# A change to a kernel

A Trainium2 kernel in raw Bass. Each change is traced through the code before it is run; then its result is given, and at the end why.

## The inputs

From the reference program:

~~~python
kernel_name = 'mk_metaformer_d2_conv_nhwc256_8b7306'
~~~

The reference program's inputs, by name, type and shape:

~~~text
x: float32 [8, 32, 32, 256]
L0_conv_Wq: float32 [256, 256]
L0_conv_Wk: float32 [256, 256]
L0_conv_Wv: float32 [256, 256]
L0_conv_Wo: float32 [256, 256]
L0_conv_ln_g: float32 [32]
L0_conv_ln_b: float32 [32]
L0_ffn_W_gat: float32 [256, 16]
L0_ffn_att_src: float32 [4, 4]
L0_ffn_att_dst: float32 [4, 4]
L0_ffn_b_gat: float32 [16]
L0_ffn_ln_gamma: float32 [16]
L0_ffn_ln_beta: float32 [16]
L0_ffn_W1: float32 [4, 256, 512]
L0_ffn_b1: float32 [4, 512]
L0_ffn_W2: float32 [4, 512, 256]
L0_ffn_b2: float32 [4, 256]
L0_ffn_edge_index: int32 [2, 1048576]
L1_conv_rhs: float32 [3, 3, 256, 256]
L1_ffn_W_gat: float32 [256, 16]
L1_ffn_att_src: float32 [4, 4]
L1_ffn_att_dst: float32 [4, 4]
L1_ffn_b_gat: float32 [16]
L1_ffn_ln_gamma: float32 [16]
L1_ffn_ln_beta: float32 [16]
L1_ffn_W1: float32 [4, 256, 512]
L1_ffn_b1: float32 [4, 512]
L1_ffn_W2: float32 [4, 512, 256]
L1_ffn_b2: float32 [4, 256]
L1_ffn_edge_index: int32 [2, 1048576]
~~~

## The kernel

This version passes the check below. Parts that the changes do not touch are left out, as marked.

~~~python
import numpy as np
import concourse.bass as bass
from concourse import mybir
from concourse.alu_op_type import AluOpType as ALU
from contextlib import ExitStack
F32 = mybir.dt.float32
BF16, F16 = mybir.dt.bfloat16, mybir.dt.float16
I32 = mybir.dt.int32
U32 = mybir.dt.uint32
ACT = mybir.ActivationFunctionType
AX = mybir.AxisListType
B, N1, N2, C = 8, 32, 32, 256
L = N1 * N2
M = B * L
P = 128
TPB = L // P
NT = M // P
KK = C // P
H, KD = 8, C // 8
HPQ = P // KD
HALF = 512
MROW = (2 * N1 - 4) * N2
class Semaphores:
    def __init__(self, nc, ctx):
        self.nc, self.own = nc, []
        ctx.callback(self.clear)
    def new(self, name):
        self.own.append(self.nc.alloc_semaphore(name))
# ... lines 29 to 45 left out
def bank_pairs():
    order = []
# ... lines 48 to 78 left out
def attention_layer(nc, x_in, x_out, w, qcos_t, qsin_t, cos_t, sin_t, decay_t, ln_g, ln_b, ident_in, blk_in, sel_in):
    with ExitStack() as ctx:
        def sb(name, shape, dt=F32):
            return ctx.enter_context(nc.sbuf_tensor("at_" + name, shape, dt))
        semaphores = Semaphores(nc, ctx)
        def sem(name):
            return semaphores.new("at_" + name)
# ... lines 86 to 127 left out
        s_x, s_xr, s_out, s_turn, s_go, s_go_p = (sem(k) for k in ("x", "xr", "out", "turn", "go", "go_p"))
# ... lines 129 to 151 left out
        def _(sp):
            def rows(ap, b, it):
# ... lines 154 to 319 left out
        def _(dve):
            def turn(b, it=None):
                at, slot, free, drained, main, head, tail = counting(b, it)
                def weigh(n):
                    hq, qn, kb = quad(n // 2)
                    h = HPQ * hq + 2 * (n % 2)
                    first = (N1 - 4 + (N1 // 2) * qn - 4 * kb) * N2
# ... lines 327 to 341 left out
                def rotate(what, hq, i):
                    done = 4 + 4 * (1 - hq) + i
                    cols = slice(HALF * (i % 2), HALF * (i % 2) + HALF)
# ... lines 345 to 351 left out
                def normalise(i):
                    dve.wait_ge(s_tr, at(2, 2) if b < B else 2 * B)
                    dve.wait_ge(s_bc, at(2, i - 1))
                    cols = slice(HALF * i, HALF * i + HALF)
# ... lines 356 to 380 left out
                def invert(half):
                    if half == 0:
                        dve.wait_ge(s_ring[slot("var", 3)], drained("var", 3))
                    cols = slice(HALF // 2 * half, HALF // 2 * half + HALF // 2)
# ... lines 385 to 422 left out
        def _(pe):
            def turn(b, it=None):
                at, slot, free, drained, main, head, tail = counting(b, it)
                def scores(u):
# ... lines 427 to 429 left out
                    for p in range(2):
                        n = 2 * u + p
                        pe.wait_ge(s_ring[slot("s", n)], free("s", n))
                        for jj in range(2):
                            rows = slice(KD * (2 * p + jj), KD * (2 * p + jj) + KD)
# ... lines 435 to 484 left out
                for u in range(NQ):
# ... lines 486 to 495 left out
                    if tail and u == SPREAD:
                        pe.wait_ge(s_rsd, at(2, 0))
                        for i in range(2):
                            pe.wait_ge(s_ring[slot("bc", i)], free("bc", i))
                            for jj in range(2):
                                rows = slice(KD * (2 * jj + i), KD * (2 * jj + i) + KD)
# ... lines 502 to 547 left out
def attention_constants():
    half = (1.0 / 10000.0 ** np.linspace(0.0, 1.0, KD // 2).astype(np.float32)).astype(np.float32)
# ... lines 550 to 561 left out
    part = np.arange(P)
# ... lines 563 to 571 left out
GH, GE = 4, 4
GF = GH * GE
HSW = GF + GH
SUMW = GH + GF
ROWW = GH + SUMW
NE = 1048576
EC = NE // P
ECH = 512
HIST = 32
LSEG = 512
LROUNDS = 3
LC = EC // LSEG * 8
# ... lines 584 to 590 stand in the diff
CHUNKS0 = ROUNDS0 * (RC // 32)
CHUNKS1 = CHUNKS0 + len(LATE_CHUNKS)
CODE_BASE = 0x04000000
JT = 168
IDX = 12
LIST0 = 160
# ... lines 597 to 607 stand in the diff
HID = 512
MB = HID // P
PAIRS = GE * NBLK
DIRECT = 8
PRE_PAIRS = PAIRS - 24
LOOPED = PAIRS - PRE_PAIRS - DIRECT
# ... lines 614 to 628 stand in the diff
            return semaphores.new(f"{tag}_s_{name}")
        def tensors(stack):
            def sb(name, shape, dt=F32):
                return stack.enter_context(nc.sbuf_tensor(f"{tag}_{name}", shape, dt))
            return sb
        sb = tensors(ctx)
        ident = sb("ident", [P, P])
        first = sb("first", [P, P])
        above = sb("above", [P, P], F16)
        not_above = sb("not_above", [P, P], F16)
# ... lines 639 to 645 stand in the diff
        vec = sb("vec", [P, 3, GF])
        hs = sb("hs", [P, NT, HSW])
        ad = sb("ad", [P, NT, GH])
# ... lines 649 to 676 left out
        sb = tensors(ctx)
        bits = sb("bits", [P, JT], I32)
# ... lines 679 to 681 left out
        one = sb("one", [P, 3, RANK, P], F16)
# ... lines 683 to 686 left out
        sent = sb("sent", [P, 2, RANK, 2 * JT], F16)
        with ExitStack() as el:
# ... lines 689 to 710 left out
            mv = sb("mv", [P, MTT, 2])
            ve = sb("ve", [P, MTT])
# ... lines 713 to 719 stand in the diff
                one_lo = sb("one_lo", [P, 2, HIST, P], BF16)
                one_hi = sb("one_hi", [P, 2, HIST, NT], BF16)
        with ExitStack() as em:
            sb = tensors(em)
# ... lines 724 to 730 left out
            rows = sb("rows", [P, JT, ROWW])
            pay = sb("pay", [P, GF, JT])
            tail = ExitStack()
            yb = tail.enter_context(nc.sbuf_tensor(f"{tag}_yb", [P, 3, GE * MTT, C], F32))
            xo = tail.enter_context(nc.sbuf_tensor(f"{tag}_xo", [P, 3, MTT, C], F32))
# ... lines 736 to 762 stand in the diff
        spare = pay[:, :, :].rearrange("p k j -> p (k j)")
# ... lines 764 to 766 left out
        def bank(name):
            return ctx.enter_context(nc.psum_tensor(f"{tag}_{name}", [P, 512], F32))
        ps_u = [bank(f"pu{i}") for i in range(2)]
        ps_d = [bank(f"pd{i}") for i in range(2)]
# ... lines 771 to 777 stand in the diff
        table = ps_r[1][:, 0:2 * JT]
        s_const, s_mem, s_none, s_vec, s_turn, s_go, s_pgo = (
            sem(k) for k in ("const", "mem", "none", "vec", "turn", "go", "pgo"))
        s_x, s_edges, s_tT = ([sem(f"{k}{i}") for i in range(2)] for k in ("x", "edges", "tT"))
        s_ve, s_sd, s_xn, s_tr, s_xnT, s_h, s_hsb, s_hs, s_free = (
            sem(k) for k in ("ve", "sd", "xn", "tr", "xnT", "h", "hsb", "hs", "free"))
        s_tot, s_top, s_one, s_hist, s_round, s_loop, s_own, s_all, s_nums, s_m8, s_more, s_list0 = (
            sem(k) for k in ("tot", "top", "one", "hist", "round", "loop", "own", "all", "nums", "m8", "more", "list0"))
        s_m128, s_rest, s_wx = sem("m128"), sem("rest"), sem("wx")
        s_w = sem("w")
        s_t = [sem("t0"), sem("t1")]
        s_y = [sem(f"y{k}") for k in range(YB)]
        s_up, s_act, s_down, s_ev, s_open, s_fill = (sem(k) for k in ("up", "act", "down", "ev", "open", "fill"))
        s_nwin, s_slots, s_src, s_rout, s_found, s_end, s_again, s_last = (
            sem(k) for k in ("nwin", "slots", "src", "rout", "found", "end", "again", "last"))
        s_e0, s_p0, s_xm, s_xe, s_ym, s_ye, s_m, s_next, s_var, s_rstd, s_dif, s_ex = (
# ... lines 794 to 799 stand in the diff
        s_out = [sem(f"out{k}") for k in range(3)]
        s_xd, s_outd = sem("xd"), sem("outd")
        s_comb = sem("comb")
        def exchange_semaphores(k, *more_names):
            return {n: sem(f"{k}_{n}") for n in ("one", "rank", "hit", "sent", "prod") + more_names}
# ... lines 805 to 808 left out
        ys_v = ys.rearrange("e m c -> (e m c)").rearrange("(t p x) -> t p x", t=NBLK, p=P)
        STORED = NBLK - BD
        TAIL_ORDER = [d for i in range(DIRECT) for d in [("direct", i)] + [
# ... lines 812 to 817 stand in the diff
        block = ctx.enter_context(nc.Block())
        @block.sync
        def _(sp):
            def block_x(b):
                sp.dma_start(xt[:, b % 2, :, :], x_in[MT * b:MT * b + MT, :].rearrange("(t p) c -> p t c", p=P)).then_inc(s_x[b % 2], 16)
# ... lines 823 to 839 left out
            sp.dma_start(w1[:, :, :, :], w["w1"]).then_inc(s_w, 16)
# ... lines 841 to 846 stand in the diff
                sp.wait_ge(s_free, b - 1)
                block_edges(b)
            sp.wait_ge(s_hs, 16 * NBLK)
            sp.dma_start(last[:, :], hs_rows[M - 1:M, :].to_broadcast([P, HSW])).then_inc(s_last, 16)
            sp.wait_ge(s_list0, 1)
            sp.dma_start(more[:, 0:LIST0], list0[:, :]).then_inc(s_more, 16)
# ... lines 853 to 856 left out
            with sp.Fori(0, n_a) as i:
                sp.wait_ge(s_m8, i + 1)
                sp.sem_inc(s_turn, 1)
                sp.dma_start(more[:, bass.ds(i * 8 + LIST0, 8)], m8[:, :].bitcast(I32)).then_inc(s_more, 16)
                sp.wait_ge(s_more, i * 16 + 32)
                sp.sem_inc(s_turn, 1)
            with sp.Fori(0, n_b) as i:
                sp.wait_ge(s_m128, i + 1)
                sp.sem_inc(s_turn, 1)
                sp.dma_start(more[:, bass.ds(n_a * 8 + i * LC + LIST0, LC)], m128[:, :].bitcast(I32)).then_inc(s_rest, 16)
                sp.wait_ge(s_rest, i * 16 + 16)
                sp.sem_inc(s_turn, 1)
            sp.dma_start(more[:, bass.ds(n_a * 8 + n_b * LC + LIST0, 16)], zeros[:, 0:16]).then_inc(s_more, 16)
            sp.wait_ge(s_more, n_a * 16 + 32)
            sp.sem_inc(s_turn, 1)
            def unit_loads(x, n, first_unit):
                with sp.Fori(0, n) as i:
                    sp.wait_ge(x["list"], i + 1)
                    sp.sem_inc(s_turn, 1)
                    sp.dma_start(lu[:, :], more[:, bass.ds(i * IDX + first_unit * IDX, IDX)]).then_inc(x["sel"], 16)
            n_u = sp.value_load(n_unit[0:1, 0:1], min_val=1, max_val=MAXUNIT - UNITS0)
            unit_loads(xu, n_u, UNITS0)
            sp.wait_ge(s_nwin, 1)
            n = sp.value_load(n_win[0:1, 0:1], min_val=1, max_val=MAXWIN)
# ... lines 881 to 886 stand in the diff
                sp.sem_inc(s_turn, 1)
                sp.dma_start(found_v, rows[:, :, :].rearrange("p j c -> p (j c)")).then_inc(s_found, 16)
                sp.sem_inc(s_end, 1)
                sp.wait_ge(s_again, m + 1)
                sp.sem_inc(s_turn, 1)
            sp.wait_ge(s_found, n * 16)
            sp.sem_inc(s_turn, 1)
            for k in range(YB):
                sp.wait_ge(s_y[k], 16 * ((PRE_PAIRS + YB - 1 - k) // YB))
            for d in range(BD):
                at = slice(MT * (STORED + d), MT * (STORED + d) + MT)
                sp.dma_start(xd[:, d, :, :], x_in[at, :].rearrange("(t p) c -> p t c", p=P)).then_inc(s_xd, 16)
            for t in range(STORED):
                b = t % 3
                if t == BP:
                    for k in range(YB):
                        sp.wait_ge(s_y[k], n * (16 * LOOPED // YB) + 16 * ((PRE_PAIRS + YB - 1 - k) // YB))
                        sp.sem_inc(s_turn, 1)
# ... lines 905 to 907 left out
                sp.dma_start(xo[:, b, :, :], x_in[at, :].rearrange("(t p) c -> p t c", p=P)).then_inc(s_tail[b], 16)
                sp.dma_start(yb[:, b, :, :].rearrange("p r c -> p (r c)"), ys_v[t, :, :]).then_inc(s_tail[b], 16)
        @block.gpsimd
        def _(pool):
            pool.memset(none[:, 0:GH], -1e30)
            pool.memset(none[:, GH:ROWW], 0.0)
# ... lines 914 to 919 stand in the diff
                pool.dma_start(hs_rows[MT * b:MT * b + MT, :].rearrange("(t p) c -> p t c", p=P),
                               hs[:, MTT * b:MTT * b + MTT, :]).then_inc(s_hs, 16)
            pool.wait_ge(s_tot, 1)
            pool.partition_all_reduce(top2[:, :], tot[:, :], P, bass.bass_isa.ReduceOp.max).then_inc(s_top, 1)
            pool.wait_ge(s_own, 1)
# ... lines 925 to 935 stand in the diff
                        pool.wait_ge(s_gat[k], m * landed(JT, GROUP, k) + 16 * GROUP * before)
                        pool.sem_inc(s_pgo, 1)
                    pool.indirect_dma_start(g[:, j, :], None, hs_rows[:, :],
                                            bass.IndirectOffsetOnAxis(ap=i_src[:, j:j + 1].bitcast(U32), axis=0)).then_inc(s_gat[k], 16)
                pool.wait_ge(s_found, m * 16 + 16)
                pool.sem_inc(s_pgo, 1)
                for c in range(NT):
                    k, before = c // FOUND_GROUP % ABREAST, c // FOUND_GROUP // ABREAST
                    if c % FOUND_GROUP == 0 and before:
# ... lines 945 to 951 stand in the diff
            for i, (kind, t) in enumerate(TAIL_ORDER):
                if kind == "stored":
                    pool.wait_ge(s_comb, i + 1)
                    pool.dma_start(x_out[MT * t:MT * t + MT, :].rearrange("(t p) c -> p t c", p=P), xo[:, t % 3, :, :]).then_inc(s_out[t % 3], 16)
                elif t % GE == GE - 1:
                    pool.wait_ge(s_comb, i + 1)
                    at = slice(MT * (STORED + t // GE), MT * (STORED + t // GE) + MT)
                    pool.dma_start(x_out[at, :].rearrange("(t p) c -> p t c", p=P), xd[:, t // GE, :, :]).then_inc(s_outd, 16)
# ... lines 960 to 963 left out
        def _(pe):
            at = [0]
            def wait(s, m, each, const):
                if m is None:
                    pe.wait_ge(s, const)
                elif m is LAST:
                    pe.wait_ge(s, n * each + (const - each))
                    pe.sem_inc(s_turn, 1)
                else:
                    pe.wait_ge(s, m * each + const)
                    pe.sem_inc(s_turn, 1)
            def up(k, q, m):
# ... lines 976 to 981 left out
                if 4 * k + q >= 2:
                    wait(s_act, m, 4 * LOOPED, 4 * k + q - 1)
# ... lines 984 to 987 left out
            def down(k, r, m):
                if r == 0:
                    wait(s_act, m, 4 * LOOPED, 4 * k + 4)
# ... lines 991 to 998 left out
            def experts(n, begin, end, m=None):
                for z in range(at[0], at[0] + n):
                    k, q = begin + z // 4, z % 4
                    if k < end:
                        up(k, q, m)
                    if begin < k <= end:
                        down(k - 1, q, m)
                at[0] += n
# ... lines 1007 to 1081 left out
            def unit_products(x, n):
                each = IDX // RANK
                with pe.Fori(0, n) as i:
                    for h in range(each):
                        pe.wait_ge(x["one"], i * each + (h + 1))
                        pe.sem_inc(s_turn, 1)
                        begin(h).then_inc(x["rank"], 1)
                        if h >= 1:
                            pe.wait_ge(x["sent"], i * each + h)
                            pe.sem_inc(s_turn, 1)
                            products(h - 1).then_inc(x["prod"], 1)
                        pe.wait_ge(x["hit"], i * each + (h + 1))
                        pe.sem_inc(s_turn, 1)
                        complete(h)
                    pe.wait_ge(x["sent"], i * each + each)
                    pe.sem_inc(s_turn, 1)
                    products(each - 1).then_inc(x["prod"], 1)
# ... lines 1099 to 1115 left out
            n = pe.value_load(n_round[0:1, 0:1], min_val=1, max_val=EC // 8)
# ... lines 1117 to 1119 left out
            pre(4 * PRE_PAIRS + 4 - at[0])
            pe.wait_ge(s_nwin, 1)
# ... lines 1122 to 1128 stand in the diff
                pe.matmul(rank, first[:, :], spread(base[:, :], RANK, P), start=True, stop=False, skip_group_check=True)
# ... lines 1130 to 1136 stand in the diff
        def _(act):
            at = [0]
            def wait(s, m, each, const):
                if m is None:
                    act.wait_ge(s, const)
                elif m is LAST:
                    act.wait_ge(s, n * each + (const - each))
                    act.sem_inc(s_go, 1)
                else:
                    act.wait_ge(s, m * each + const)
                    act.sem_inc(s_go, 1)
            def load_tokens(t):
                act.dma_start(tt[:, t % 2, :, :].rearrange("p k l -> p (k l)"),
                              tT[t, :, :, :].rearrange("p k l -> p (k l)")).then_inc(s_t[t % 2], 16)
            def gelu(k, q, m):
                wait(s_up, m, 4 * LOOPED, 4 * k + q + 1)
# ... lines 1153 to 1161 left out
            def evict(k, q, m):
                wait(s_down, m, 2 * LOOPED, 2 * k + q + 1)
                if q == 0 and k >= YB:
                    wait(s_y[k % YB], m, 16 * LOOPED // YB, 16 * (k // YB))
                act.activation(yst[:, k % YB, 2 * q:2 * q + 2, :], ps_d[q][:, :].rearrange("p (r c) -> p r c", c=C),
                               ACT.Copy).then_inc(s_ev, 1)
                if q == 1:
                    wait(s_ev, m, 2 * LOOPED, 2 * k + 2)
# ... lines 1170 to 1172 left out
            def fill(k, q, m):
                if k >= 1:
                    wait(s_ev, m, 2 * LOOPED, 2 * k - 1 + q)
                act.activation(ps_d[q][:, :].rearrange("p (r c) -> p r c", c=C),
                               b2[:, k % GE, :].unsqueeze(1).to_broadcast([P, 2, C]), ACT.Copy).then_inc(s_fill, 1)
            def experts(n, begin, end, m=None):
                for z in range(at[0], at[0] + n):
                    k, q = begin + z // 4, z % 4
                    if k < end:
                        gelu(k, q, m)
                    if begin < k <= end and q % 2 and m is not LAST:
                        evict(k - 1, q // 2, m)
                    if k < end and q % 2:
                        fill(k, q // 2, m)
                at[0] += n
# ... lines 1188 to 1251 left out
        def _(dve):
            steps = [0]
            def then(ins):
                steps[0] += 1
                ins.then_inc(s_vec, 1)
                dve.wait_ge(s_vec, steps[0])
# ... lines 1258 to 1282 left out
            def drain(b):
                dve.wait_ge(s_h, b + 1)
                tiles = slice(MTT * b, MTT * b + MTT)
# ... lines 1286 to 1288 left out
            def scan(c):
                dve.wait_ge(s_edges[c % 2], 32 * (c // 2 + 1))
                s, cols = c % 2, slice(ECH * c, ECH * c + ECH)
# ... lines 1292 to 1314 left out
            for b in range(NBLK):
# ... lines 1316 to 1318 left out
                if b >= 1:
# ... lines 1320 to 1326 stand in the diff
            then(dve.tensor_scalar(fa[:, 0:EC // SEG], segs[:, :], -8.0 * ROUNDS0, 0.0, ALU.add, ALU.max))
            then(dve.tensor_scalar(fa[:, 0:EC // SEG], fa[:, 0:EC // SEG], 8.0 * LATE, None, ALU.min))
            then(dve.tensor_reduce(tot[:, 2:3], fa[:, 0:EC // SEG], AX.X, ALU.add))
            dve.nop().then_inc(s_tot, 1)
            def hot(into, digit, q, n, first, width):
                cols = slice(first, first + width)
# ... lines 1333 to 1335 left out
            def hots(q, first, width):
                hot(one_lo, lo, q, P, first, width)
                hot(one_hi, hi, q, NT, first, width).then_inc(s_one, 1)
# ... lines 1339 to 1424 left out
            def mark(x, h):
                cols = slice(RANK * h, RANK * h + RANK)
                dve.tensor_tensor(one[:, h % 3, :, :], iota_ps.unsqueeze(1).to_broadcast([P, RANK, P]),
                                  pb[:, cols].unsqueeze(2).to_broadcast([P, RANK, P]), ALU.is_equal).then_inc(x["one"], 1)
            def place(x, h, halves, before_rank, free):
# ... lines 1430 to 1434 left out
                cols = slice(RANK * h, RANK * h + RANK)
# ... lines 1436 to 1443 left out
                dve.tensor_tensor(sent[:, h % 2, :, :].rearrange("p c (k a b) -> p c k a b", k=2, b=2),
                                  is_at[:, :, :].rearrange("p c (a b) -> p c a b", b=2).unsqueeze(2).to_broadcast([P, RANK, 2, JT // 2, 2]),
                                  digit[:, cols, :, :].unsqueeze(3).to_broadcast([P, RANK, 2, JT // 2, 2]),
                                  ALU.mult).then_inc(x["sent"], 1)
            def unit_places(x, n):
                each = IDX // RANK
                with dve.Fori(0, n) as i:
                    dve.wait_ge(x["sel"], i * 16 + 16)
                    dve.sem_inc(s_go, 1)
                    dve.wait_ge(x["prod"], i * each + 1)
                    dve.sem_inc(s_go, 1)
# ... lines 1455 to 1457 left out
                    def ranked(h):
                        dve.wait_ge(x["rank"], i * each + (h + 1))
                        dve.sem_inc(s_go, 1)
                    def free(h):
                        dve.wait_ge(x["prod"], i * each + (h + 1))
                        dve.sem_inc(s_go, 1)
# ... lines 1464 to 1469 stand in the diff
                place(xa, h, HALVES0, lambda h: dve.wait_ge(xa["rank"], h + 1), lambda h: dve.wait_ge(xa["prod"], h))
            dve.wait_ge(xa["prod"], HALVES0)
            dve.nop().then_inc(xu["prod"], 1)
# ... lines 1473 to 1484 left out
            def sort():
                then(dve.tensor_copy(low_of[:, :], table[:, JT:2 * JT]))
                then(dve.scalar_tensor_tensor(rawf, table[:, 0:JT], 1024.0, low_of[:, :], ALU.mult, ALU.add))
                for r in range(JT // 8):
                    then(dve.max(orderf[:, 8 * r:8 * r + 8], rawf))
                    if r + 1 < JT // 8:
# ... lines 1491 to 1496 stand in the diff
            dve.wait_ge(s_slots, 1)
            then(dve.tensor_reduce(most[:, :], rank[:, 0, :], AX.X, ALU.max))
            ceiling(windows[:, :], most[:, :], JT, 0.5)
# ... lines 1500 to 1505 stand in the diff
            then(dve.tensor_scalar(n_round[:, 0:1], ia[:, 0:1], 3, None, ALU.logical_shift_right))
# ... lines 1507 to 1538 left out
            then(dve.tensor_tensor(of_last[:, :, :], ad[:, :, :], last[:, GF:HSW].unsqueeze(1).to_broadcast([P, NT, GH]), ALU.add))
# ... lines 1540 to 1542 left out
            then(dve.tensor_copy(state[:, :, GH:SUMW], hs[:, :, 0:GF]))
            n = dve.value_load(n_win[0:1, 0:1], min_val=1, max_val=MAXWIN)
# ... lines 1545 to 1573 stand in the diff
                then(dve.tensor_scalar(done[:, :], done[:, :], 1.0, None, ALU.add))
                then(dve.tensor_scalar(shift[:, :], shift[:, :], -float(JT), None, ALU.add))
                then(dve.tensor_copy(base[:, :], shift[:, 0:1].to_broadcast([P, P])))
                dve.nop().then_inc(xb["prod"], 1)
                dve.nop().then_inc(xb["list"], 1)
                dve.nop().then_inc(s_next, 1)
# ... lines 1580 to 1585 stand in the diff
                flat = [a[:, :, :].rearrange("p h j -> p (h j)") for a in (e, rm, pen)]
                then(dve.tensor_tensor(e[:, :, :], g[:, :, GF:HSW].rearrange("p j h -> p h j"), adj[:, :, :], ALU.add))
                then(dve.tensor_scalar(rm[:, :, :], e[:, :, :], 0.2, None, ALU.mult))
                then(dve.tensor_tensor(e[:, :, :], e[:, :, :], rm[:, :, :], ALU.max))
                then(dve.tensor_tensor_scan(flat[1], flat[2], flat[0], -1e30, ALU.add, ALU.max))
                xm0 = xm[:, 0, :, :].rearrange("p h j -> p (h j)")
                dve.tensor_tensor(xm0[:, 1:GH * JT], flat[1][:, 0:GH * JT - 1], flat[1][:, 1:GH * JT], ALU.subtract)
# ... lines 1593 to 1599 stand in the diff
                then(ins)
                for h in range(GH):
                    dve.tensor_tensor_scan(rows[:, :, GH + h], fac[:, h, :], xe[:, 1, h, :], 0.0, ALU.mult, ALU.add)
                for k in range(GF):
                    ins = dve.tensor_tensor_scan(rows[:, :, 2 * GH + k], fac[:, k // GE, :], pay[:, k, :], 0.0, ALU.mult, ALU.add)
                then(ins)
                dve.wait_ge(s_m, m + 1)
                dve.sem_inc(s_go, 1)
# ... lines 1608 to 1613 left out
                then(dve.tensor_tensor(ym[:, 1, :, :], of_last[:, :, :], top[:, :, :], ALU.subtract))
                dve.tensor_scalar(ym[:, 1, :, :], ym[:, 1, :, :], 0.0, None, ALU.min).then_inc(s_e0, 1)
# ... lines 1616 to 1621 stand in the diff
                then(dve.tensor_tensor(den, den, ye[:, 0, :, :], ALU.mult))
                for h in range(GH):
                    cols = slice(GH + GE * h, GH + GE * h + GE)
                    dve.tensor_tensor(state[:, :, cols], state[:, :, cols], ye[:, 0, :, h:h + 1].to_broadcast([P, NT, GE]), ALU.mult)
                    ins = dve.tensor_tensor(sum2[:, :, cols], last[:, GE * h:GE * h + GE].unsqueeze(1).to_broadcast([P, NT, GE]),
# ... lines 1627 to 1631 left out
                for k in range(ABREAST):
                    dve.wait_ge(s_fnd[k], m * landed(NT, FOUND_GROUP, k) + landed(NT, FOUND_GROUP, k))
                    dve.sem_inc(s_go, 1)
# ... lines 1635 to 1640 left out
                dve.sem_inc(s_go, 1)
                then(dve.tensor_tensor(den, den, ye[:, 0, :, :], ALU.mult))
                then(dve.tensor_tensor(den2, res[:, :, GH:2 * GH], ye[:, 1, :, :], ALU.mult))
                for h in range(GH):
                    cols = slice(GH + GE * h, GH + GE * h + GE)
                    dve.tensor_tensor(state[:, :, cols], state[:, :, cols], ye[:, 0, :, h:h + 1].to_broadcast([P, NT, GE]), ALU.mult)
                    ins = dve.tensor_tensor(sum2[:, :, cols], res[:, :, GH + GH + GE * h:GH + GH + GE * h + GE],
                                            ye[:, 1, :, h:h + 1].to_broadcast([P, NT, GE]), ALU.mult)
                then(ins)
# ... lines 1650 to 1655 stand in the diff
                dve.sem_inc(s_again, 1)
            steps[0] = 0
# ... lines 1658 to 1730 left out
def conv_layer(nc, x_in, x_out, rhs_in, ident_in):
    with ExitStack() as ctx:
        def sb(name, shape, dt=F32):
            return ctx.enter_context(nc.sbuf_tensor(f"cv_{name}", shape, dt))
        semaphores = Semaphores(nc, ctx)
        def sem(name):
            return semaphores.new(f"cv_s_{name}")
# ... lines 1738 to 1811 left out
        def _(act):
            act.wait_ge(s_mem, 2)
            def padded(b):
                s = b % 2
                for t in range(TPB):
# ... lines 1817 to 1820 left out
                    rows = slice(1 + 4 * t, 5 + 4 * t)
# ... lines 1822 to 1831 left out
            def then(ins):
                steps[0] += 1
                ins.then_inc(s_vec, 1)
                dve.wait_ge(s_vec, steps[0])
# ... lines 1836 to 1936 left out
def build(nc, a, out):
    def dram(name, shape, dt=F32):
        return nc.dram_tensor(name, shape, dt).ap()
    x1, x2, x3 = (dram(n, (M, C)) for n in ("x1", "x2", "x3"))
    tT = dram("tT", (NBLK, P, KK, MT))
    ys = dram("ys", (GE, M, C))
# ... lines 1943 to 1953 stand in the diff
    conv_layer(nc, x2, x3, a["rhs"], a["ident"])
    gated_experts(1, x3, out)
def kernel(**inputs):
# ... lines 1957 to 1965 left out
    arrays = {
        "x": np.ascontiguousarray(inputs["x"].reshape(M, C)),
        "w_att": np.ascontiguousarray(np.stack([rows_first(w.T) for w in (wq, wq[swapped], wk, wk[swapped], wv, wo)], axis=1)),
# ... lines 1969 to 1971 left out
        "first": np.ascontiguousarray(np.broadcast_to(np.arange(P)[:, None] == 0, (P, P)).astype(np.float32)),
        "above": np.triu(np.ones((P, P), np.float32), 1).astype(np.float16),
# ... lines 1974 to 1980 stand in the diff
    for layer in range(2):
        f, t = f"L{layer}_ffn_", f"L{layer}_"
# ... lines 1983 to 1985 left out
        arrays[t + "b1"] = np.ascontiguousarray(inputs[f + "b1"].reshape(GE, MB, P).transpose(2, 0, 1))
# ... lines 1987 to 1996 left out
~~~

## The check

Each version is built for the chip and then run in the instruction-level simulator with its race detector on. The run must end, and the outputs must be finite and agree with the reference within bounds. A version can fail by a data race, a semaphore race, a deadlock, NaN or inf, wrong values, a read of memory that it has not written, or a refusal by the build. The simulator fills memory that was never written with NaN and refuses most reads of bytes that still belong to an earlier tile.

## Change 1, to the kernel above

~~~diff
--- before.py
+++ after.py
@@ -584,7 +584,7 @@
 SEG = 256
 RC = EC // SEG * 8
 ROUNDS0 = 4
-ROUNDS1 = 2
+ROUNDS1 = 0
 LATE = 1
 PASSES = 6
 LATE_CHUNKS = (32, 16)
@@ -597,11 +597,11 @@
 UNITS0 = LIST0 // IDX
 RANK = 3
 HALVES0 = UNITS0 * IDX // RANK
+SPOTS = 4
 GROUP = 12
 FOUND_GROUP = 8
 ABREAST = 3
 MORE = 742 * IDX
-LOOK = 42
 MT = 512
 MTT = MT // P
 NBLK = M // MT
@@ -614,15 +614,14 @@
 BP, BL, BD = (n // GE for n in (PRE_PAIRS, LOOPED, DIRECT))
 YB = 2
 PRE_NODES = (0, 0, 0, 1, 1, 1, 2, 2, 2, 2, 2, 2, 2, 2, 2, 2)
-PRE_ROUND = 11
+PRE_ROUND = 14
 PRE_LISTS = 33
-PRE_LATE = 14
+PRE_LATE = 20
 PRE_UNIT = 4
-IN_FRONT = 18
-IN_SCAN = 20
-IN_CLAMPED = 32
-IN_MERGE = 56
-def ffn_layer(nc, tag, x_in, x_out, w, consts, tT, ys, hs_rows, found, more):
+IN_SCAN = 6
+IN_CLAMPED = 12
+IN_MERGE = 36
+def ffn_layer(nc, tag, x_in, x_out, w, consts, tT, ys, hs_rows, found, more, spots):
     with ExitStack() as ctx:
         semaphores = Semaphores(nc, ctx)
         def sem(name):
@@ -639,7 +638,7 @@
         ones = sb("ones", [P, P], F16)
         places = sb("places", [P, JT], F16)
         iota = sb("iota", [P, P], BF16)
-        part = sb("part", [P, 2])
+        part = sb("part", [P, 3])
         wg = sb("wg", [P, KK, GF + 2 * GH])
         a_s = sb("a_s", [P, GF])
         a_d = sb("a_d", [P, GF])
@@ -713,7 +712,23 @@
             sd = sb("sd", [P, MTT])
             rstd = sb("rstd", [P, MTT])
             tmp = sb("tmp", [P, MTT, GF])
-            code = sb("code", [P, EC], I32)
+            with ExitStack() as coded:
+                code = tensors(coded)("code", [P, EC], I32)
+            with ExitStack() as sorted_:
+                sb = tensors(sorted_)
+                g = sb("g", [P, JT, HSW])
+                raw = sb("raw", [P, JT], I32)
+                order = sb("order", [P, JT], I32)
+                i_src = sb("i_src", [P, JT], I32)
+                cf = sb("cf", [P, JT])
+                cb = sb("cb", [P, JT], BF16)
+                keep = sb("keep", [P, 2, JT])
+                ge = sb("ge", [P, NT + 1])
+                has = sb("has", [P, NT])
+                at_row = sb("at_row", [P, 2, NT])
+                i_row = sb("i_row", [P, 2, 2, NT], I32)
+                work = sb("work", [P, NT // 2, JT], BF16)
+                slot_of = sb("slot_of", [P, 2, JT])
             nodes.close()
             with ExitStack() as hots:
                 sb = tensors(hots)
@@ -736,27 +751,19 @@
             xd = tail.enter_context(nc.sbuf_tensor(f"{tag}_xd", [P, BD, MTT, C], F32))
             tail.close()
             res = sb("res", [P, NT, ROWW])
-            cb = sb("cb", [P, JT], BF16)
-            keep = sb("keep", [P, JT])
             pen = sb("pen", [P, GH, JT])
-            work = sb("work", [P, NT, JT], BF16)
-            ge = sb("ge", [P, NT + 1])
-            has = sb("has", [P, NT])
-            at_row = sb("at_row", [P, NT])
-            i_row = sb("i_row", [P, NT], I32)
+            keeps = sb("keeps", [P, GH, JT])
+            own = sb("own", [P, JT, SPOTS])
             adj = sb("adj", [P, GH, JT])
             e = sb("e", [P, GH, JT])
             rm = sb("rm", [P, GH, JT])
             xm = sb("xm", [P, 2, GH, JT])
             xe = sb("xe", [P, 2, GH, JT])
-            fac = sb("fac", [P, GH, JT])
-            g = sb("g", [P, JT, HSW])
-            raw = sb("raw", [P, JT], I32)
-            order = sb("order", [P, JT], I32)
-            i_src = sb("i_src", [P, JT], I32)
-            cf = sb("cf", [P, JT])
-        is_col = work[:, :, :].rearrange("p c j -> p (c j)").rearrange("p (j c) -> p j c", c=NT)
-        prod = pay[:, :, :].rearrange("p k j -> p (k j)")[:, 0:LOOK * NT].rearrange("p (j c) -> p j c", c=NT)
+        spot = pay[:, :, :].rearrange("p k j -> p (k j)").rearrange("p (k j h) -> p k j h", k=SPOTS, h=GH)
+        owned = rows[:, :, :].rearrange("p j c -> p (j c)")[:, 0:SPOTS * JT * GH].rearrange("p (k j h) -> p k j h", k=SPOTS, h=GH)
+        starts = xm[:, 0, :, :]
+        fac = keeps
+        blanks = sent[:, :, :, :].rearrange("p a c j -> p (a c j)").bitcast(F32)[:, JT * GH // 2:JT * GH // 2 + JT * GH]
         tm = new[:, :, :]
         flat_rows = rows[:, :, :].rearrange("p j c -> p (j c)")
         acc, t16 = (flat_rows[:, NT * GF * k:NT * GF * k + NT * GF].rearrange("p (t f) -> p t f", f=GF) for k in range(2))
@@ -771,7 +778,6 @@
         ps_r = [bank(f"pr{i}") for i in range(2)]
         ps_h, ps_c = bank("ph"), bank("pc")
         iota_ps = ps_c[:, 0:P]
-        ad_ps = ps_c[:, P:P + NT * GH].rearrange("p (t h) -> p t h", h=GH)
         h_node = ps_h[:, 0:MTT * (GF + 2 * GH)].rearrange("p (t f) -> p t f", f=GF + 2 * GH)
         hist = ps_h[:, 0:NT]
         rank = ps_r[0][:, 0:RANK * P].rearrange("p (a b) -> p a b", b=P)
@@ -794,6 +800,8 @@
             sem(k) for k in ("e0", "p0", "xm", "xe", "ym", "ye", "m", "next", "var", "rstd", "dif", "ex"))
         s_gat = [sem(f"gat{k}") for k in range(ABREAST)]
         s_fnd = [sem(f"fnd{k}") for k in range(ABREAST)]
+        s_put = [sem(f"put{k}") for k in range(SPOTS)]
+        s_blanks, s_first, s_spot = sem("blanks"), sem("first"), sem("spot")
         def landed(n, group, k):
             return 16 * group * len(range(k, n // group, ABREAST))
         s_tail = [sem(f"tail{k}") for k in range(3)]
@@ -812,6 +820,7 @@
             ("stored", t) for t in range(i * STORED // DIRECT, (i + 1) * STORED // DIRECT)]]
         edges_v = w["edges"].rearrange("a (p n) -> a p n", p=P)
         found_v = found[0:P * JT, :].rearrange("(p j) c -> p (j c)", j=JT)
+        spots_v = [a[0:P * JT, :].rearrange("(p j) c -> p (j c)", j=JT) for a in spots]
         MAXWIN = NE // JT + 1
         MAXUNIT = MORE // IDX
         FIRSTS, RESTS = (LROUNDS * LC - LIST0) // 8, LSEG // 8 - LROUNDS
@@ -841,6 +850,8 @@
             sp.dma_start(w2[:, :, :, :], w["w2"]).then_inc(s_w, 16)
             sp.wait_ge(s_mem, 1)
             sp.dma_start(found[P * JT:P * JT + 1, :], none[:, :]).then_inc(s_none, 16)
+            for k in range(SPOTS):
+                sp.dma_start(spots_v[k], blanks).then_inc(s_blanks, 16)
             for b in range(2, NBLK):
                 sp.wait_ge(s_xn, b - 1)
                 block_x(b)
@@ -881,6 +892,10 @@
             with sp.Fori(0, n) as m:
                 sp.wait_ge(s_next, m + 1)
                 sp.sem_inc(s_turn, 1)
+                for k in range(SPOTS):
+                    sp.wait_ge(s_put[k], m * (16 * NT // SPOTS) + 16 * NT // SPOTS)
+                    sp.sem_inc(s_turn, 1)
+                    sp.dma_start(spot[:, k, :, :].rearrange("p j h -> p (j h)"), spots_v[k]).then_inc(s_spot, 16)
                 n_more = sp.value_load(n_next[0:1, 0:1], min_val=1, max_val=MAXUNIT)
                 unit_loads(xb, n_more, 0)
                 sp.wait_ge(s_rout, m + 1)
@@ -914,6 +929,7 @@
             pool.memset(ones[:, :], 1.0)
             pool.memset(zero[:, :], 0.0)
             pool.memset(blank[:, :], 0.0)
+            pool.memset(blanks, 0.0)
             pool.memset(zeros[:, :], 0).then_inc(s_mem, 1)
             for b in range(NBLK):
                 pool.wait_ge(s_hsb, b + 1)
@@ -925,11 +941,21 @@
             pool.partition_all_reduce(n_all[:, :], n_own[:, :], P, bass.bass_isa.ReduceOp.max).then_inc(s_all, 1)
             pool.wait_ge(s_hs, 16 * NBLK)
             pool.wait_ge(s_none, 16)
+            pool.wait_ge(s_blanks, 16 * SPOTS)
             pool.wait_ge(s_nwin, 1)
             n = pool.value_load(n_win[0:1, 0:1], min_val=1, max_val=MAXWIN)
             with pool.Fori(0, n) as m:
                 pool.wait_ge(s_src, m + 1)
                 pool.sem_inc(s_pgo, 1)
+                pool.wait_ge(s_first, m + 1)
+                pool.sem_inc(s_pgo, 1)
+                for c in range(NT):
+                    k, before = c % SPOTS, c // SPOTS
+                    if before:
+                        pool.wait_ge(s_put[k], m * (16 * NT // SPOTS) + 16 * before)
+                        pool.sem_inc(s_pgo, 1)
+                    pool.indirect_dma_start(spots[k][:, :], bass.IndirectOffsetOnAxis(ap=i_row[:, 0, 1, c:c + 1].bitcast(U32), axis=0),
+                                            ad[:, c, :], None).then_inc(s_put[k], 16)
                 for j in range(JT):
                     k, before = j // GROUP % ABREAST, j // GROUP // ABREAST
                     if j % GROUP == 0 and before:
@@ -945,7 +971,7 @@
                         pool.wait_ge(s_fnd[k], m * landed(NT, FOUND_GROUP, k) + 16 * FOUND_GROUP * before)
                         pool.sem_inc(s_pgo, 1)
                     pool.indirect_dma_start(res[:, c, :], None, found[:, :],
-                                            bass.IndirectOffsetOnAxis(ap=i_row[:, c:c + 1].bitcast(U32), axis=0)).then_inc(s_fnd[k], 16)
+                                            bass.IndirectOffsetOnAxis(ap=i_row[:, 0, 0, c:c + 1].bitcast(U32), axis=0)).then_inc(s_fnd[k], 16)
                 pool.sem_inc(s_end, 1)
                 pool.wait_ge(s_again, m + 1)
                 pool.sem_inc(s_pgo, 1)
@@ -1122,7 +1148,6 @@
             n = pe.value_load(n_win[0:1, 0:1], min_val=1, max_val=MAXWIN)
             with pe.Fori(0, n) as m:
                 at[0] = 0
-                experts(IN_FRONT, PRE_PAIRS, PRE_PAIRS + LOOPED, m)
                 pe.wait_ge(s_next, m + 1)
                 pe.sem_inc(s_turn, 1)
                 n_more = pe.value_load(n_next[0:1, 0:1], min_val=1, max_val=MAXUNIT)
@@ -1130,7 +1155,7 @@
                 empty_table()
                 unit_products(xb, n_more)
                 pe.sem_inc(s_end, 1)
-                experts(4 * LOOPED + 4 - IN_FRONT, PRE_PAIRS, PRE_PAIRS + LOOPED, m)
+                experts(4 * LOOPED + 4, PRE_PAIRS, PRE_PAIRS + LOOPED, m)
             at[0] = 0
             experts(4 * (PAIRS - PRE_PAIRS - LOOPED) + 4, PRE_PAIRS + LOOPED, PAIRS, LAST)
         @block.scalar
@@ -1320,7 +1345,6 @@
                     drain(b - 1)
             drain(NBLK - 1)
             restart()
-            then(dve.tensor_copy(ad_ps, ad[:, :, :]))
             then(dve.tensor_reduce(tot[:, 0:1], lsegs[:, :], AX.X, ALU.max))
             then(dve.tensor_scalar(fa[:, 0:EC // SEG], segs[:, :], -8.0 * (ROUNDS0 + LATE), 0.0, ALU.add, ALU.max))
             then(dve.tensor_reduce(tot[:, 1:2], fa[:, 0:EC // SEG], AX.X, ALU.add))
@@ -1464,6 +1488,7 @@
                     for h in range(each):
                         place(x, h, each, ranked, free)
                     restart()
+            dve.wait_ge(s_blanks, 16 * SPOTS)
             points(list0[:, :], LIST0)
             mark(xa, 0)
             for h in range(HALVES0):
@@ -1491,6 +1516,31 @@
                         then(dve.match_replace(rawf, orderf[:, 8 * r:8 * r + 8], rawf, 0.0))
                 then(dve.tensor_copy(order[:, :], orderf))
                 dve.tensor_scalar(i_src[:, :], order[:, :], M - 1, None, ALU.bitwise_and).then_inc(s_src, 1)
+            def targets():
+                then(dve.tensor_scalar(bits[:, :], order[:, :], 13, 0x7F, ALU.logical_shift_right, ALU.bitwise_and))
+                then(dve.tensor_scalar(cf[:, :], bits[:, :], -64.0, None, ALU.add))
+                dve.tensor_copy(cb[:, :], cf[:, :])
+                dve.memset(keep[:, 1, 0:1], 0.0)
+                dve.memset(ge[:, NT:NT + 1], 0.0)
+                dve.tensor_tensor(keep[:, 1, 1:JT], cf[:, 1:JT], cf[:, 0:JT - 1], ALU.is_equal)
+                then(dve.tensor_scalar(raw[:, :], bits[:, :], SPOTS - 1, None, ALU.bitwise_and))
+                dve.scalar_tensor_tensor(slot_of[:, 1, :], keep[:, 1, :], -2.0 * SPOTS, raw[:, :], ALU.mult, ALU.add)
+                for half in range(2):
+                    tiles = slice(NT // 2 * half, NT // 2 * half + NT // 2)
+                    then(dve.tensor_tensor(work[:, :, :], cb[:, :].unsqueeze(1).to_broadcast([P, NT // 2, JT]),
+                                           iota_ps[:, tiles].unsqueeze(2).to_broadcast([P, NT // 2, JT]), ALU.is_ge))
+                    then(dve.tensor_reduce(ge[:, tiles], work[:, :, :], AX.X, ALU.add))
+                dve.tensor_tensor(has[:, :], ge[:, 0:NT], ge[:, 1:NT + 1], ALU.is_gt)
+                dve.tensor_scalar(at_row[:, 0, :], ge[:, 0:NT], part[:, 0:1], None, ALU.add)
+                then(dve.tensor_scalar(at_row[:, 1, :], ge[:, 1:NT + 1], part[:, 1:2], None, ALU.add))
+                then(dve.tensor_tensor(at_row[:, :, :], at_row[:, :, :], has[:, :].unsqueeze(1).to_broadcast([P, 2, NT]), ALU.mult))
+                dve.tensor_scalar(i_row[:, 1, 0, :], at_row[:, 0, :], float(P * JT), None, ALU.add)
+                then(dve.tensor_scalar(i_row[:, 1, 1, :], at_row[:, 1, :], part[:, 2:3], None, ALU.add))
+            def turn_to_next():
+                dve.tensor_copy(keep[:, 0, :], keep[:, 1, :])
+                dve.tensor_copy(slot_of[:, 0, :], slot_of[:, 1, :])
+                then(dve.tensor_copy(i_row[:, 0, :, :], i_row[:, 1, :, :]))
+                dve.sem_inc(s_first, 1)
             rounds(0, ROUNDS1)
             restart()
             unit_places(xu, n_u)
@@ -1500,6 +1550,8 @@
             then(dve.tensor_copy(n_win[:, :], windows[:, :]))
             dve.nop().then_inc(s_nwin, 1)
             sort()
+            targets()
+            turn_to_next()
             rounds(ROUNDS1, ROUNDS0)
             then(dve.tensor_scalar(t1[:, :], top2[:, 2:3], -8.0 * PASSES, top2[:, 1:2], ALU.add, ALU.max))
             then(dve.tensor_scalar(ia[:, 0:1], t1[:, :], 7.0, 8.0, ALU.add, ALU.max))
@@ -1545,29 +1597,6 @@
             dve.sem_clear(s_vec)
             with dve.Fori(0, n) as m:
                 steps[0] = 0
-                then(dve.tensor_scalar(bits[:, :], order[:, :], 13, 0x7F, ALU.logical_shift_right, ALU.bitwise_and))
-                then(dve.tensor_scalar(cf[:, :], bits[:, :], -64.0, None, ALU.add))
-                dve.tensor_copy(cb[:, :], cf[:, :])
-                dve.memset(keep[:, 0:1], 0.0)
-                then(dve.tensor_tensor(keep[:, 1:JT], cf[:, 1:JT], cf[:, 0:JT - 1], ALU.is_equal))
-                then(dve.tensor_scalar(pen[:, :, :], keep[:, :].unsqueeze(1).to_broadcast([P, GH, JT]), -1.0, 1e30,
-                                       ALU.add, ALU.mult))
-                dve.memset(ge[:, NT:NT + 1], 0.0)
-                then(dve.tensor_tensor(work[:, :, :], cb[:, :].unsqueeze(1).to_broadcast([P, NT, JT]),
-                                       iota_ps[:, 0:NT].unsqueeze(2).to_broadcast([P, NT, JT]), ALU.is_ge))
-                then(dve.tensor_reduce(ge[:, 0:NT], work[:, :, :], AX.X, ALU.add))
-                then(dve.tensor_tensor(has[:, :], ge[:, 0:NT], ge[:, 1:NT + 1], ALU.is_gt))
-                then(dve.tensor_scalar(at_row[:, :], ge[:, 0:NT], part[:, 0:1], None, ALU.add))
-                then(dve.tensor_tensor(at_row[:, :], at_row[:, :], has[:, :], ALU.mult))
-                then(dve.tensor_scalar(i_row[:, :], at_row[:, :], float(P * JT), None, ALU.add))
-                then(dve.tensor_tensor(is_col, cb[:, :].unsqueeze(2).to_broadcast([P, JT, NT]),
-                                       iota_ps[:, 0:NT].unsqueeze(1).to_broadcast([P, JT, NT]), ALU.is_equal))
-                for h in range(GH):
-                    for q in range(JT // LOOK):
-                        cols = slice(LOOK * q, LOOK * q + LOOK)
-                        then(dve.tensor_tensor(prod, is_col[:, cols, :],
-                                               ad_ps[:, :, h].unsqueeze(1).to_broadcast([P, LOOK, NT]), ALU.mult))
-                        then(dve.tensor_reduce(adj[:, h, cols], prod, AX.X, ALU.add))
                 then(dve.tensor_scalar(t1[:, :], windows[:, :], done[:, 0:1], 0.0, ALU.subtract, ALU.is_gt))
                 then(dve.tensor_tensor(t1[:, :], t1[:, :], units[:, :], ALU.mult))
                 then(dve.tensor_scalar(n_next[:, :], t1[:, :], 1.0, None, ALU.max))
@@ -1580,6 +1609,17 @@
                 n_more = dve.value_load(n_next[0:1, 0:1], min_val=1, max_val=MAXUNIT)
                 restart()
                 unit_places(xb, n_more)
+                dve.tensor_copy(keeps[:, :, :], keep[:, 0, :].unsqueeze(1).to_broadcast([P, GH, JT]))
+                dve.tensor_scalar(pen[:, :, :], keep[:, 0, :].unsqueeze(1).to_broadcast([P, GH, JT]), -1.0, 1e30, ALU.add, ALU.mult)
+                then(dve.tensor_tensor(own[:, :, :], slot_of[:, 0, :].unsqueeze(2).to_broadcast([P, JT, SPOTS]),
+                                       iota_ps[:, 0:SPOTS].unsqueeze(1).to_broadcast([P, JT, SPOTS]), ALU.is_equal))
+                dve.wait_ge(s_spot, m * (16 * SPOTS) + 16 * SPOTS)
+                dve.sem_inc(s_go, 1)
+                for k in range(SPOTS):
+                    ins = dve.tensor_tensor(owned[:, k, :, :], spot[:, k, :, :], own[:, :, k].unsqueeze(2).to_broadcast([P, JT, GH]), ALU.mult)
+                then(ins)
+                then(dve.tensor_reduce(starts, owned.rearrange("p k j h -> p h j k"), AX.X, ALU.add))
+                then(dve.tensor_tensor_scan(*(a.rearrange("p h j -> p (h j)") for a in (adj[:, :, :], keeps[:, :, :], starts)), 0.0, ALU.mult, ALU.add))
                 for k in range(ABREAST):
                     dve.wait_ge(s_gat[k], m * landed(JT, GROUP, k) + landed(JT, GROUP, k))
                     dve.sem_inc(s_go, 1)
@@ -1593,7 +1633,7 @@
                 then(dve.tensor_tensor(xm[:, 1, :, :], e[:, :, :], rm[:, :, :], ALU.subtract))
                 dve.tensor_scalar(xm[:, :, :, :], xm[:, :, :, :], 0.0, None, ALU.min).then_inc(s_xm, 1)
                 dve.wait_ge(s_xe, m + 1)
-                dve.tensor_tensor(fac[:, :, :], xe[:, 0, :, :], keep[:, :].unsqueeze(1).to_broadcast([P, GH, JT]), ALU.mult)
+                dve.tensor_tensor(fac[:, :, :], xe[:, 0, :, :], keeps[:, :, :], ALU.mult)
                 for h in range(GH):
                     ins = dve.tensor_tensor(pay[:, GE * h:GE * h + GE, :], g[:, :, GE * h:GE * h + GE].rearrange("p j e -> p e j"),
                                             xe[:, 1, h:h + 1, :].to_broadcast([P, GE, JT]), ALU.mult)
@@ -1616,6 +1656,7 @@
                 dve.wait_ge(s_slots, m + 2)
                 dve.sem_inc(s_go, 1)
                 sort()
+                targets()
                 dve.wait_ge(s_p0, m + 1)
                 dve.sem_inc(s_go, 1)
                 then(dve.tensor_tensor(ye[:, 1, :, :], ye[:, 1, :, :], over(count[:, :], GH), ALU.mult))
@@ -1650,6 +1691,7 @@
                 then(dve.tensor_tensor(state[:, :, :], state[:, :, :], sum2[:, :, :], ALU.add))
                 dve.wait_ge(s_end, m * 3 + 3)
                 dve.sem_inc(s_go, 1)
+                turn_to_next()
                 dve.sem_clear(s_vec)
                 for name in ("list", "one", "sel", "rank", "hit", "sent", "prod"):
                     dve.sem_clear(xb[name])
@@ -1943,11 +1985,12 @@
     hs_rows = dram("hs_rows", (M, HSW))
     found = dram("found", (P * JT + 1, ROWW))
     more = dram("more", (P, MORE), I32)
+    spots = [dram(f"spots{k}", (P * JT + P, GH)) for k in range(SPOTS)]
     consts = {n: a[n] for n in ("ident", "first", "above", "not_above", "places", "iota_row", "part", "iota")}
     def gated_experts(layer, x_in, x_out):
         w = {n: a[f"L{layer}_{n}"] for n in ("w_gat", "att_src", "att_dst", "b_gat", "ln_gamma", "ln_beta",
                                             "w1", "b1", "w2", "b2", "edges")}
-        ffn_layer(nc, f"l{layer}", x_in, x_out, w, consts, tT, ys, hs_rows, found, more)
+        ffn_layer(nc, f"l{layer}", x_in, x_out, w, consts, tT, ys, hs_rows, found, more, spots)
     attention_layer(nc, a["x"], x1, a["w_att"], a["qcos"], a["qsin"], a["cos"], a["sin"], a["decay"], a["ln_g"], a["ln_b"],
                     a["ident"], a["blk"], a["sel"])
     gated_experts(0, x1, x2)
@@ -1974,7 +2017,7 @@
         "not_above": np.tril(np.ones((P, P), np.float32)).astype(np.float16),
         "places": np.ascontiguousarray(np.broadcast_to(np.arange(JT)[None, :], (P, JT))).astype(np.float16),
         "iota_row": np.ascontiguousarray(np.broadcast_to(np.arange(P)[None, :], (P, P))).astype(mybir.dt.np(BF16)),
-        "part": np.stack([np.arange(P) * JT - 1 - P * JT, np.arange(P)], axis=1).astype(np.float32),
+        "part": np.stack([np.arange(P) * JT - 1 - P * JT, np.arange(P) * JT - P * JT - np.arange(P), P * JT + np.arange(P)], axis=1).astype(np.float32),
         "iota": np.ascontiguousarray(np.broadcast_to(np.arange(P)[None, :, None], (P, P, HIST))).astype(mybir.dt.np(BF16)),
         "rhs": np.ascontiguousarray(inputs["L1_conv_rhs"].reshape(TAPS, KK, P, C).transpose(2, 1, 0, 3)),
     }
~~~

### Trace

1. The diff, in its order.
 - ROUNDS1 2→0, SPOTS=4, LOOK and IN_FRONT removed, PRE_*/IN_* changed.
 - `part` gets 3 columns.
 - `g`, `raw`, `order`, `i_src`, `keep`, `work` and others move into `sorted_`, over `code`.
 - `keeps` and `own` are new. `spot` lies on `pay`, `owned` on `rows`, `starts` on `xm`, `fac` on `keeps`, `blanks` on `sent`.
 - `ad_ps` goes. `s_put`, `s_blanks`, `s_first`, `s_spot` are new.
 - SP writes blanks to the `spots` DRAM tensors and reads them back per window.
 - Pool scatters `ad`.
 - PE loses its front experts.
 - DVE gets `targets`, `turn_to_next` and a scan in place of the `is_col` products.

2. Do the blanks fit and reach DRAM in time? `sent` holds 2*3*336 = 2016 fp16, or 1008 fp32. `blanks` is 336..1007, which is 672 = JT*GH, and one row of `spots_v` is 168*4 = 672. The memset precedes `pool.memset(zeros...).then_inc(s_mem, 1)`, SP waits `s_mem` 1, and DVE waits `s_blanks` 64 before the first `place` writes `sent`. Pool waits 64 before scattering. Ordered on all three sides.

3. Are the scatter rows right and distinct? With `ge[c]` entries at column ≥ c in descending order, the first slot of c is `ge[c+1]`. The value is (ge[c+1] + p*168 - 21504 - p)*has + 21504 + p. With has = 1 this is p*168 + ge[c+1]; with has = 0 it is 21504 + p, inside the P*JT+P rows. Each partition has its own row, so no DMA repeats an index, a case the Trainium skill's DMA page warns about.

4. Can two scatters to one tensor overlap? For k = 0, c = 0, 4, ..., 60. At c = 4 Pool waits m*256 + 16, at c = 60 m*256 + 240, and the sixteenth brings 256. SP waits m*256 + 256. One DMA at a time is in flight per `s_put[k]`, so every threshold has one meaning.

5. Could the next window's scatter overtake SP's read? The read raises `s_spot`; DVE waits m*64 + 64 in the same window. Only later does `turn_to_next` raise `s_first` to m+2, and Pool additionally waits `s_again` m+1. The first window uses `s_first` = 1 from the call before the loop. That closes the write-after-read.

6. Is `i_row[:, 0]` replaced under a DMA? `turn_to_next` follows `dve.wait_ge(s_end, m * 3 + 3)`, the `s_fnd` waits and `s_spot`. All gathers and scatters have landed by then. `targets` inside the window writes only index 1.

7. Does `spot` on `pay` collide? Size: 4*168*4 = 2688 = 16*168. SP writes it after `s_next` m+1, and the previous window's scans of `pay` carry `then`. DVE reads `spot` before it writes `pay` again, with a `then` between. Lines 764 to 766 may place more names on `spare`; they are left out, so a use inside `unit_places` cannot be checked.

8. `owned` takes 2688 of the 4032 floats of `rows`. The previous DMA from `rows` to `found` was awaited by Pool before the gathers whose `s_fnd` DVE awaited. `starts` on `xm[:, 0]`: the scalar engine's reads ended before `s_xe` m. Both reuses are ordered.

9. Are the adj values right? `slot_of` = (bits & 3) - 8*keep. At a segment start it is 0..3 and equals c % 4, since column = bits - 64 and 64 is divisible by 4. Elsewhere it is negative and matches nothing. The reduce over k picks one tensor's value, and the scan keep*state + start carries it. Keep is 0 at j = 0, so each head restarts in the flattened scan. Empty slots read blanks or an older finite value, never NaN. `fac` overwrites `keeps` element for element, and `keeps` is refilled each window.

10. DVE hazards inside `targets`. `keep[:, 1, :]` and `cb` are followed by a `then` on `raw` before use. Each `work` half is reduced with `then` before the second half overwrites it. `has` and both `at_row` rows precede a `then`. `slot_of` is followed by many. `turn_to_next` ends in `then` before `sem_inc`, and `s_vec` is cleared only after it.

11. Does the moved group fit over `code`? Bytes: g 13440; raw, order, i_src 2016; cf 672; cb 336; keep 1344; ge 260; has 256; at_row 512; i_row 1024; work 10752; slot_of 1344. The sum is 31956, below 8192*4 = 32768. `nodes.close()` comes after, and `hots` needs 16384 + 8192 bytes. Whether that reaches the `code` offset, whether `em` reaches it, and whether a later round reads `code` depend on left-out lines, 689 to 710, 724 to 730 and 1507 to 1538 among them. Nothing printed reads `code` after `sort`.

12. Tail buffers may cover this region: does a late write hit them? SP's loads of `xd`, `xo` and `yb` follow its own `s_again` wait for the last window, and DVE raises `s_again` after `turn_to_next`. Every write of the group is finished.

13. Deadlock? SP now waits `s_put` before `unit_loads`. The scatters need `s_src`, `s_first` and `s_again` of the preceding window only, none of which needs this window's lists. PE waits `s_next` first, then products, then all 4*16+4 = 68 expert steps. The scalar engine's marks 6, 12, 36 stay below 68, and PE's experts wait directly for no semaphore that DVE raises. `s_end` still gets three increments. No cycle appears.

14. ROUNDS1 = 0 makes `rounds(0, 0)` the early part and `rounds(0, 4)` the late one. The per-engine PRE_* counts share constants, and PE's last `pre` takes the remainder of 164. The engines' calls around them are left out.

15. Removed names: `LOOK`, `ad_ps`, `is_col` and the variable `prod` appear in no remaining printed line, and `IN_FRONT` only in its removed definition and in PE lines that were removed. `iota_ps` is still used and still defined. `part` has three columns in both array and tensor. The scatter takes SBUF source and DRAM target on Pool, the engine the Trainium skill's DMA page gives for indirect transfers.

16. Weighing. The riskiest new access is the repeated scatter and read-back of `spots`, closed by `s_put` at m*256 + 256 and `s_spot` before `s_first`. The remaining doubt is the unseen offset of `code` against `em` and `hots`. No printed line leads to a failure, so a pass is the forecast.

Verdict before the run: it passes the check (chance of passing: 71 in 100).

### Result

The version passed the check. It also gave the right result on a Trainium2 chip.

## Why change 1 passed

A near version failed with a data race:

~~~text
RaceCondition: Single-core race (core 0)
WRITE(spots) without proper synchronization with prior op WRITE(spots) that updates l0_s_put0 to 16, but this WRITE only waited on l0_s_put0 >= 0. Both are SDMA packets (numbered per (queue, engine) ring, over the whole run, in the order their producers registered them): prior is packet #16 on SWDGE queue 0 (qPoolDynamic) engine 8; current is packet #17 on SWDGE queue 0 (qPoolDynamic) engine 8: same ring (engine 8), but no packet from #16 up to (not including) #17 carries DMB or WB, and a bit on the later packet itself orders nothing before it. Remedy: DMB or WB on the earlier packet (or one b [cut]
[cut]
~~~

From that version to this one (the hunks that bear on the fault; 10 others are left out):

~~~diff
--- before.py
+++ after.py
@@ -598,4 +598,5 @@
 RANK = 3
 HALVES0 = UNITS0 * IDX // RANK
+SPOTS = 4
 GROUP = 12
 FOUND_GROUP = 8
@@ -798,5 +801,5 @@
         s_gat = [sem(f"gat{k}") for k in range(ABREAST)]
         s_fnd = [sem(f"fnd{k}") for k in range(ABREAST)]
-        s_put = [sem(f"put{k}") for k in range(ABREAST)]
+        s_put = [sem(f"put{k}") for k in range(SPOTS)]
         s_blanks, s_first, s_spot = sem("blanks"), sem("first"), sem("spot")
         def landed(n, group, k):
@@ -887,10 +891,10 @@
             n = sp.value_load(n_win[0:1, 0:1], min_val=1, max_val=MAXWIN)
             with sp.Fori(0, n) as m:
-                for k in range(ABREAST):
-                    sp.wait_ge(s_put[k], m * landed(NT, FOUND_GROUP, k) + landed(NT, FOUND_GROUP, k))
-                    sp.sem_inc(s_turn, 1)
-                sp.dma_start(spot[:, :, :].rearrange("p j h -> p (j h)"), spots_v).then_inc(s_spot, 16)
                 sp.wait_ge(s_next, m + 1)
                 sp.sem_inc(s_turn, 1)
+                for k in range(SPOTS):
+                    sp.wait_ge(s_put[k], m * (16 * NT // SPOTS) + 16 * NT // SPOTS)
+                    sp.sem_inc(s_turn, 1)
+                    sp.dma_start(spot[:, k, :, :].rearrange("p j h -> p (j h)"), spots_v[k]).then_inc(s_spot, 16)
                 n_more = sp.value_load(n_next[0:1, 0:1], min_val=1, max_val=MAXUNIT)
                 unit_loads(xb, n_more, 0)
@@ -947,9 +951,9 @@
                 pool.sem_inc(s_pgo, 1)
                 for c in range(NT):
-                    k, before = c // FOUND_GROUP % ABREAST, c // FOUND_GROUP // ABREAST
-                    if c % FOUND_GROUP == 0 and before:
-                        pool.wait_ge(s_put[k], m * landed(NT, FOUND_GROUP, k) + 16 * FOUND_GROUP * before)
+                    k, before = c % SPOTS, c // SPOTS
+                    if before:
+                        pool.wait_ge(s_put[k], m * (16 * NT // SPOTS) + 16 * before)
                         pool.sem_inc(s_pgo, 1)
-                    pool.indirect_dma_start(spots[:, :], bass.IndirectOffsetOnAxis(ap=i_row[:, 0, 1, c:c + 1].bitcast(U32), axis=0),
+                    pool.indirect_dma_start(spots[k][:, :], bass.IndirectOffsetOnAxis(ap=i_row[:, 0, 1, c:c + 1].bitcast(U32), axis=0),
                                             ad[:, c, :], None).then_inc(s_put[k], 16)
                 for j in range(JT):
@@ -1976,5 +1986,5 @@
     found = dram("found", (P * JT + 1, ROWW))
     more = dram("more", (P, MORE), I32)
-    spots = dram("spots", (P * JT + P, GH))
+    spots = [dram(f"spots{k}", (P * JT + P, GH)) for k in range(SPOTS)]
     consts = {n: a[n] for n in ("ident", "first", "above", "not_above", "places", "iota_row", "part", "iota")}
     def gated_experts(layer, x_in, x_out):
~~~

The easiest place to break is the scatter of `ad` into DRAM. In the near version all 64 scatters of a window went to one tensor `spots`. They waited on `s_put[k]` only when `c % FOUND_GROUP == 0 and before`. So the scatters at c = 0 and c = 1 had nothing between them. The message fits that pair (likely): the prior write raises `l0_s_put0` to 16, while the later one waited only for 0. The reported packets are neighbours on the same ring, and the message says that no packet from the first up to the second carries a barrier bit, so the ring alone does not order the writes; the Trainium skill's DMA page agrees that a shared queue is no substitute for a wait on the first DMA's semaphore.

Here four tensors are used with k = c % 4, each with its own semaphore. For every c ≥ 4, `pool.wait_ge(s_put[k], m * (16 * NT // SPOTS) + 16 * before)` waits until the previous scatter into that tensor has landed in full. Across windows, SP reads only after m*256 + 256. DVE then waits for `s_spot` at m*64 + 64 before the `turn_to_next` that lets Pool go on through `s_first`.

The values still merge: `slot_of` is c % 4 at a segment start and negative elsewhere, so one tensor supplies each start. The rule comes from the message and the DMA page. The rows computed for different c are distinct, except each partition's spare row, which is never read. The near version's harm on a chip is therefore doubtful (not run).

The trace in hindsight. The forecast was right. Step 4 decided it: thresholds m*256 + 16 at c = 4, m*256 + 240 at c = 60 and a total of 256 per tensor all recount, and they are what the near version lacked. Step 5 closed the reuse in the next window. The 31956 bytes of step 11, the 2688 of 4032 floats of step 8 and the 68 and 164 expert steps also recount. Steps 7, 11 and 14 rested on left-out lines: other names on `spare`, the offset of `code` against `hots` and `em`, later reads of `code`, and the expert calls around `rounds`. The result settles those for the checked run, and the chip's right result supports it.

To carry over. When indirect DMAs scatter repeatedly into one DRAM tensor and can write the same rows, check that each write waits for the full increment of the previous write to those rows, because a shared queue or ring does not order them. If the target is split into several tensors, also check that each has its own semaphore where a wait names less than the total of all the writes in flight, and that the read-back is finished before the next round of writes.
